# A change to a kernel

A Trainium2 kernel in raw Bass. Each change is traced through the code before it is run; then its result is given, and at the end why.

## The inputs

From the reference program:

~~~python
kernel_name = 'mk_hybrid_d1_jaxref_r8_cb97f6'
~~~

The reference program's inputs, by name, type and shape:

~~~text
L0_attn_a_x: float32 [8, 512, 128]
L0_attn_a_wq: float32 [128, 128]
L0_attn_a_bq: float32 [128]
L0_attn_a_wk: float32 [128, 128]
L0_attn_a_bk: float32 [128]
L0_attn_a_wv: float32 [128, 128]
L0_attn_a_bv: float32 [128]
L0_attn_a_wp: float32 [128, 128]
L0_attn_a_bp: float32 [128]
L0_attn_b_W_attn: float32 [128, 384]
L0_attn_b_b_attn: float32 [384]
L0_attn_b_W_proj: float32 [128, 128]
L0_attn_b_b_proj: float32 [128]
L0_ffn_Wq: float32 [128, 512]
L0_ffn_Wk: float32 [128, 512]
L0_ffn_Ws: float32 [128, 40]
L0_ffn_Wd: float32 [128, 40]
L0_ffn_Wv: float32 [5, 128, 64]
L0_ffn_Wo: float32 [5, 64, 128]
~~~

## The kernel

This version passes the check below. Parts that the changes do not touch are left out, as marked.

~~~python
import numpy as np
import concourse.bass as bass
from concourse import mybir
from contextlib import ExitStack
def attention_and_mixture(nc, x, wa, wp, ba, bv, bp, tab, wqk, wgv, wo, ident_in, mask_in, out):
    F32, BF = mybir.dt.float32, mybir.dt.bfloat16
    ALU, ACT, AX = mybir.AluOpType, mybir.ActivationFunctionType, mybir.AxisListType
    B, T, C = x.shape
    P = 128
    NT = T // P
    ROUNDS = wa.shape[0]
    UNITS = ROUNDS * B
    HEAD, LAST = 3, UNITS + 3
    EPS = 1e-5
    HA, DA = 16, C // 16
    GA = 4
    SA = HA // GA
# ... lines 18 to 23 left out
    HF, DF, E = 8, 64, wo.shape[0] // 64
    GF = 2
    SF = HF // GF
# ... lines 27 to 30 left out
    ZCH = [(0, 128), (128, 256), (256, NX)]
# ... lines 32 to 40 left out
    NA_B = len(BANKS_A1)
    NF_B = GF * NT
    ctx = ExitStack()
    with ctx:
        def sb(name, shape, dt=F32):
            return ctx.enter_context(nc.sbuf_tensor(name, shape, dt))
# ... lines 47 to 52 left out
        class Signal:
            def __init__(self, name, per, unit=1, times=UNITS):
                self.sem = ctx.enter_context(nc.semaphore(name))
                self.per, self.unit, self.times = per, unit, times
                self.first = per * unit
            def at(self, j, n, lag=0):
                value = j * self.first + ((1 - lag) * self.per + n) * self.unit
                return min(max(value, 0), (self.times + 1) * self.first) if isinstance(j, int) else value
        ident = sb("ident", [P, P])
# ... lines 62 to 72 left out
        xnT = sb("xnT", [C, T])
# ... lines 74 to 85 left out
        PT = sb("PT", [P, 2, NA_B, 512])
# ... lines 87 to 94 left out
        stage = sb("stage", [P, 2, PAIRS, T])
        maskf = stage[:, 0, 0, 0:P]
        Qb = sb("Qb", [P, PAIRS, T], BF)
        Kb = sb("Kb", [P, PAIRS, T], BF)
        QF = sb("QF", [DF + 1, HF, T])
# ... lines 100 to 121 stand in the diff
        Y = pb("Y")
# ... lines 123 to 145 stand in the diff
        BEFORE1 = [sum(N_BANKS[i % NS] for i in range(AHEAD, AHEAD + s)) for s in range(NS)]
        m0_filled = Signal("m0_filled", len(M0_USES), times=LAST)
        m0_drained = Signal("m0_drained", len(M0_USES), times=LAST)
# ... lines 149 to 153 left out
        exps_done = Signal("exps_done", N1, times=LAST)
        y_filled = Signal("y_filled", NS, times=LAST)
        y_copied = Signal("y_copied", NS, times=LAST)
        NSET = 6
# ... lines 158 to 164 stand in the diff
        xrF_loaded = Signal("xrF_loaded", 1, 16)
        resA_stored = Signal("resA_stored", 1, 16)
        resF_stored = Signal("resF_stored", 1, 16)
# ... lines 168 to 170 left out
        rowsF_in = Signal("rowsF_in", SF, 16)
# ... lines 172 to 174 left out
        varA_ready = Signal("varA_ready", 1)
        varF_ready = Signal("varF_ready", 1)
        rstdA_ready = Signal("rstdA_ready", 1)
        rstdF_ready = Signal("rstdF_ready", 1)
        xnA_ready = Signal("xnA_ready", 1)
        xnF_ready = Signal("xnF_ready", 1)
        rot_ready = Signal("rot_ready", 2)
        part0_ready = Signal("part0_ready", 2)
        rest1_ready = Signal("rest1_ready", 2)
        part1_ready = Signal("part1_ready", 2)
        part2_ready = Signal("part2_ready", 2)
        nmb_ready = Signal("nmb_ready", SA)
        masked = Signal("masked", SA * NA_B)
        cast_done = Signal("cast_done", 2 * PAIRS)
# ... lines 189 to 195 stand in the diff
        lnF_chain = Signal("lnF_chain", 2)
        outA_chain = Signal("outA_chain", 1)
# ... lines 198 to 205 stand in the diff
            return (m0_filled if use in M0_USES else m1_filled).sem
        def is_free(use):
            return (m0_drained if use in M0_USES else m1_drained).sem
        def filled(k, use, lag=0):
            uses, signal = (M0_USES, m0_filled) if use in M0_USES else (M1_USES, m1_filled)
            return signal.sem, signal.at(k, uses.index(use) + 1, lag)
        def drained(k, use, lag=0):
            uses, signal = (M0_USES, m0_drained) if use in M0_USES else (M1_USES, m1_drained)
            return signal.sem, signal.at(k, uses.index(use) + 1, lag)
        def free_for(k, use, lag=0):
# ... lines 216 to 218 left out
        def parts_of(j):
            return dict(a=0 <= j - 1 < UNITS, f=0 <= j - 2 < UNITS, f_end=0 <= j - 3 < UNITS, a_prep=0 <= j < UNITS,
                        f_prep=0 <= j - 1 < UNITS)
# ... lines 222 to 330 left out
        def _(pe):
# ... lines 332 to 336 left out
            def iteration(j, a, f, f_end, a_prep, f_prep):
# ... lines 338 to 444 left out
                def value_transposes(slot):
# ... lines 446 to 450 left out
                    t = bank(use)
                    for i in range(NT):
                        last = nc.tensor.transpose(t[:, i * P:(i + 1) * P], ySB[:, i * P:(i + 1) * P], ident[:, :])
                    last.then_inc(is_full(use), 1)
                def denominators(slot):
                    g = (slot - 1) % NS - SA
# ... lines 457 to 467 stand in the diff
                    use = f"denT{g}"
                    if not has_values(slot):
                        return skip(use)
                    pe.wait_ge(*drained(j, f"den{g}"))
                    pe.wait_ge(*free_for(j, use))
# ... lines 473 to 479 stand in the diff
                        return skip(use)
                    if use == "A xnT":
                        pe.wait_ge(xnA_ready.sem, xnA_ready.at(j, 1))
                    else:
                        pe.wait_ge(xnF_ready.sem, xnF_ready.at(j, 1, 1))
                    pe.wait_ge(*free_for(j, use))
                    t = bank(use)
                    for i in range(NT):
                        last = nc.tensor.transpose(t[:, i * P:(i + 1) * P], xn[:, i, :], ident[:, :])
                    last.then_inc(is_full(use), 1)
                def a_project(use):
# ... lines 491 to 499 left out
                def a_project_values():
                    if not a_prep:
                        return skip("A v")
                    pe.wait_ge(*free_for(j, "A v"))
                    t = bank("A v")
                    for i in range(NT):
                        last = nc.tensor.matmul(t[:, i * C:(i + 1) * C], xnT[:, i * P:(i + 1) * P], wa_s[:, 4, :],
                                                start=True, stop=True)
                    last.then_inc(is_full("A v"), 1)
# ... lines 509 to 540 left out
                def f_gates(i):
                    use = f"F gate{i}"
                    if not f_prep:
                        return skip(use)
                    pe.wait_ge(*free_for(j, use))
                    t = bank(use)
                    nc.tensor.matmul(t[:, 0:NG + NX], xnT[:, i * P:(i + 1) * P], wgv_s[:, :],
                                     start=True, stop=True).then_inc(is_full(use), 1)
                def z_transposes(c):
# ... lines 550 to 558 left out
                    for i in range(NT):
                        zi = Z[:, i, :, :].rearrange("p e d -> p (e d)")
                        last = nc.tensor.transpose(t[0:hi - lo, i * P:(i + 1) * P], zi[:, lo:hi], ident[:, :])
                    last.then_inc(is_full(use), 1)
                def f_output():
# ... lines 564 to 569 left out
                    for i in range(NT):
                        for c, (lo, hi) in enumerate(ZCH):
                            last = nc.tensor.matmul(t[:, i * C:(i + 1) * C], ZT[0:hi - lo, c, i * P:(i + 1) * P],
                                                    wo_s[0:hi - lo, c, :], start=(c == 0), stop=(c == 2))
                    last.then_inc(is_full("F out"), 1)
                for slot in range(NS):
                    for b in range(STEPS):
                        if b < N_BANKS[slot]:
                            pass2(slot, b)
                        if b < N_BANKS[(slot + AHEAD) % NS]:
                            pass1(slot, b)
# ... lines 581 to 627 stand in the diff
                iteration(j, **ALL)
            for j in range(UNITS, LAST):
                iteration(j, **parts_of(j))
        @block.scalar
        def _(act):
            for s in (exps_done, y_copied, part0_ready, part1_ready, sig_e):
                act.sem_inc(s.sem, s.first)
            act.wait_ge(consts_loaded.sem, 16 * NSET)
            nc.scalar.activation(identb[:, :], ident[:, :], ACT.Copy).then_inc(consts_cast.sem, 1)
            nc.scalar.activation(maskb[:, :], maskf, ACT.Copy).then_inc(consts_cast.sem, 1)
            def iteration(j, a, f, f_end, a_prep, f_prep):
                def drain(use, dst, src):
                    act.wait_ge(*filled(j, use))
                    nc.scalar.activation(dst, src, ACT.Copy).then_inc(is_free(use), 1)
                def exps(slot, b):
# ... lines 643 to 651 stand in the diff
                def rows(group):
                    if not (a_prep if group == 0 else a if group < SA else f):
                        return
                    t = bank(f"rows{group}")
                    if group < SA:
                        act.wait_ge(rowsA_in.sem, rowsA_in.at(j, 2 * group, 1 if group else 0))
                        drain(f"rows{group}", mrowA[:, :], t[:, :].bitcast(BF)[0:2 * GA * NT, 0:P])
# ... lines 659 to 661 left out
                def part0(qk):
                    act.wait_ge(rot_ready.sem, rot_ready.at(j, qk + 1))
                    if qk == 0:
                        act.wait_ge(scattered.sem, scattered.at(j, 0))
                    nc.scalar.activation(parts[:, qk, 0, :], rot, ACT.Copy).then_inc(part0_ready.sem, 1)
                def part1(qk):
                    act.wait_ge(rest1_ready.sem, rest1_ready.at(j, qk + 1))
                    nc.scalar.activation(parts[:, qk, 1, :], rot2, ACT.Copy).then_inc(part1_ready.sem, 1)
                def f_stage(p):
                    if p == 0:
                        act.wait_ge(qf_in.sem, qf_in.at(j, 4, 2))
                    for i, use in enumerate((f"F q{p}", f"F k{p}")):
                        drain(use, stage[:, i, p, :], bank(use)[:, :])
                def f_gates(i):
                    use = f"F gate{i}"
                    if i == 0:
                        act.wait_ge(v_mult.sem, v_mult.at(j, v_mult.per, 2))
                    act.wait_ge(*filled(j, use))
                    nc.scalar.activation(gate[:, i, :, :].rearrange("p g e -> p (g e)"), bank(use)[:, 0:NG], ACT.Copy)
                    nc.scalar.activation(xv[:, i, :], bank(use)[:, NG:NG + NX], ACT.Copy).then_inc(is_free(use), 1)
                for slot in range(NS):
                    for b in range(STEPS):
# ... lines 684 to 729 stand in the diff
                                                 ACT.Exp, scale=-1.0).then_inc(sig_e.sem, 1)
            for j in range(HEAD):
# ... lines 732 to 737 left out
        def _(dve):
            for s in (m0_drained, m1_drained, s1_drained, resA_ready, resF_ready, varA_ready, varF_ready, xnA_ready,
                      xnF_ready, nmb_ready, cast_done, v_mult, z_mult, lnA_chain, lnF_chain, outA_chain, maxA_chain,
                      normA_chain, pick_chain, mix_chain):
                dve.sem_inc(s.sem, s.first)
            nc.vector.memset(Qs[:, :, :], 0.0).then_inc(dve_init.sem, 1)
            nc.vector.memset(Ks[:, :, :], 0.0).then_inc(dve_init.sem, 1)
            nc.vector.memset(Y[:, :], 0.0).then_inc(dve_init.sem, 1)
            nc.vector.memset(Vs[:, :, :, :], 1.0).then_inc(dve_init.sem, 1)
# ... lines 747 to 758 stand in the diff
                    dve.wait_ge(chain.sem, chain.at(j, 1, lag))
                    apart(dve)
                    for i in range(NT):
                        last = nc.vector.bn_aggr(mv[:, i, :], stats[:, i, :])
# ... lines 763 to 768 stand in the diff
                                                       ALU.subtract, ALU.mult)
                    last.then_inc(xn_ready.sem, 1)
                def rotate(qk, half):
                    use = (("A q", "A qp"), ("A k", "A kp"))[qk][half]
# ... lines 773 to 780 left out
                def a_values():
                    dve.wait_ge(y_filled.sem, y_filled.at(j, SA + 1))
                    dve.wait_ge(*filled(j, "A v"))
                    nc.vector.tensor_tensor(
                        Vs[:, :, :, 0:DA], bank("A v")[:, :].rearrange("p (t h d) -> p t h d", t=NT, h=HA),
                        bv_s[:, :].rearrange("p (h d) -> p h d", h=HA).unsqueeze(1).broadcast_to([P, NT, HA, DA]),
                        ALU.add).then_inc(is_free("A v"), 1)
# ... lines 788 to 826 left out
                def a_output():
# ... lines 828 to 833 left out
                    dve.wait_ge(*filled(j, "A out"))
                    flat = res[:, :, :].rearrange("p t c -> p (t c)")
                    nc.vector.tensor_tensor(flat, bank("A out")[:, :], flat, ALU.add).then_inc(resA_ready.sem, 1)
                    dve.wait_ge(resA_ready.sem, resA_ready.at(j, 1, 1))
                    dve.sem_inc(is_free("A out"), 1)
                def f_cast(p):
# ... lines 840 to 913 stand in the diff
                    dve.wait_ge(*filled(j, "F out"))
                    nc.vector.tensor_tensor(res[:, :, :].rearrange("p t c -> p (t c)"), bank("F out")[:, :],
                                            xr[:, :, :].rearrange("p t c -> p (t c)"), ALU.add).then_inc(resF_ready.sem, 1)
                    dve.wait_ge(resF_ready.sem, resF_ready.at(j, 1, 3))
                    dve.sem_inc(is_free("F out"), 1)
                for slot in range(NS):
                    nxt = (slot + 1) % NS
                    if nxt < SA and (a if nxt else a_prep):
                        split_maxima(nxt, 1 if nxt else 0)
                    for b in range(STEPS):
# ... lines 924 to 955 stand in the diff
                iteration(j, **ALL)
            for j in range(UNITS, LAST):
# ... lines 958 to 965 stand in the diff
                def mask(slot, b):
                    pool.wait_ge(exps_done.sem, exps_done.at(j, BEFORE2[slot] + b + 1))
                    apart(pool)
                    for h, kt, col in BANKS_A2[b]:
                        v = PT[:, slot % 2, b, col:col + P]
                        last = nc.gpsimd.affine_select(out=v, in_=v, compare_op=ALU.is_ge, fill=0.0, base=0,
                                                       pattern=[[1, P]], channel_multiplier=-1)
                    last.then_inc(masked.sem, 1)
                def rot_sum(qk):
                    for use in (("A q", "A qp"), ("A k", "A kp"))[qk]:
                        pool.wait_ge(*drained(j, use))
                    nc.gpsimd.tensor_tensor(rot, rot, rot2, ALU.add).then_inc(rot_ready.sem, 1)
                def rest1(qk):
                    pool.wait_ge(part0_ready.sem, part0_ready.at(j, qk + 1))
                    nc.gpsimd.tensor_tensor(rot2, rot, parts[:, qk, 0, :], ALU.subtract).then_inc(rest1_ready.sem, 1)
                def part2(qk):
# ... lines 982 to 1057 stand in the diff
                iteration(j, **ALL)
            for j in range(UNITS, LAST):
                iteration(j, **parts_of(j))
def kernel(L0_attn_a_x, L0_attn_a_wq, L0_attn_a_bq, L0_attn_a_wk, L0_attn_a_bk, L0_attn_a_wv, L0_attn_a_bv, L0_attn_a_wp,
# ... lines 1062 to 1066 left out
    B, T, C = x.shape
# ... lines 1068 to 1089 left out
    E, _, DH = Wv.shape
# ... lines 1091 to 1113 left out
~~~

## The check

Each version is built for the chip and then run in the instruction-level simulator with its race detector on. The run must end, and the outputs must be finite and agree with the reference within bounds. A version can fail by a data race, a semaphore race, a deadlock, NaN or inf, wrong values, a read of memory that it has not written, or a refusal by the build. The simulator fills memory that was never written with NaN and refuses most reads of bytes that still belong to an earlier tile.

## Change 1, to the kernel above

~~~diff
--- before.py
+++ after.py
@@ -100,22 +100,25 @@
         KF = sb("KF", [DF + 1, HF, T])
         gate = sb("gate", [P, NT, 2 * HF, E])
         xv = sb("xv", [P, NT, NX])
-        cmp_ = sb("cmp", [P, NT * 2 * HF, E, E], BF)
         pick = sb("pick", [P, NT, 2 * HF, E])
         wv_s = sb("wv_s", [P, NT, HF, E])
         Vf = sb("Vf", [P, NT, HF, DF])
         nmaxF = sb("nmaxF", [P, HF, NT])
         mrowF = sb("mrowF", [GF * NT, P])
-        ksum = sb("ksum", [P, GF, T])
-        rot, rot2 = ksum[:, 0, :], ksum[:, 1, :]
+        rotated = sb("rotated", [P, 2, T])
+        rot, rot2 = rotated[:, 0, :], rotated[:, 1, :]
+        cmp_ = rotated[:, :, :].rearrange("p a t -> p (a t)").bitcast(BF)[:, 0:NT * 2 * HF * E * E].rearrange(
+            "p (g a b) -> p g a b", a=E, b=E)
         ones = sb("ones", [P, 32])
-        dSB = sb("dSB", [2 * 32, T])
+        dSB = sb("dSB", [P, T])
+        denF = sb("denF", [P, NT, GF])
         recF = sb("recF", [P, NT, GF])
         wz = sb("wz", [P, NT, GF, E])
         Z = sb("Z", [P, NT, E, DF])
-        ztmp = sb("ztmp", [P, NT, E, DF])
-        vtmp = ztmp[:, :, :, :].rearrange("p t e d -> p (t e d)")[:, 0:2 * HF * DF].rearrange(
-            "p (j h d) -> p j h d", j=2, h=HF)
+        ztmp = sb("ztmp", [P, 2, NT, E, DF])
+        VBUF = 4
+        vtmp = ztmp[:, :, :, :, :].rearrange("p b t e d -> p (b t e d)")[:, 0:VBUF * HF * DF].rearrange(
+            "p (j h d) -> p j h d", j=VBUF, h=HF)
         ZT = stage[:, 0, 0:3, :]
         S1 = [pb("S1a"), pb("S1b"), pb("S1c")]
         S2 = [pb("S2a"), pb("S2b")]
@@ -123,23 +126,25 @@
         M0, M1 = pb("M0"), pb("M1")
         M0_USES = ["rows1", "den3", "denT3",
                    "rows2", "ZT0", "ZT2",
-                   "A xnT", "rows3", "A qp",
-                   "A kp", "rows4",
+                   "rows3", "A xnT", "A qp",
+                   "rows4", "A kp",
                    "rows5",
-                   "A yNT", "rows6", "den0", "denT0",
-                   "rows7", "den1", "F xnT", "denT1", "F k0", "F k1",
-                   "F k2", "F k3", "rows0", "den2", "F gate1", "denT2", "F gate3"]
+                   "rows6", "A yNT", "den0", "denT0",
+                   "rows7", "F xnT", "den1", "F k0", "denT1",
+                   "rows0", "F k1", "F k2", "F k3", "F gate1", "den2", "F gate3", "denT2"]
         M1_USES = ["YT7",
                    "ZT1", "F out", "YT0",
                    "A q", "YT1",
                    "A k", "YT2",
                    "YT3",
-                   "A out", "A v", "YT4",
-                   "F q0", "YT5", "F q1",
-                   "F q2", "F q3", "F gate0", "F gate2", "YT6"]
+                   "A v", "A out", "YT4",
+                   "F q0", "YT5",
+                   "F q1", "F q2", "F q3", "F gate0", "F gate2", "YT6"]
         N_BANKS = [NA_B] * SA + [NF_B] * SF
         NS = SA + SF
         STEPS = NA_B
+        V_STEPS = [(s, b) for s, bs in ((2, (0, 1, 2, 3, 4, 7, 8)), (3, (0, 1, 2, 3, 6, 7, 8)), (4, (0, 1, 2, 3, 4, 5)))
+                   for b in bs]
         N1 = sum(N_BANKS)
         AHEAD = 2
         BEFORE2 = [sum(N_BANKS[:s]) for s in range(NS)]
@@ -158,7 +163,7 @@
         consts_loaded = Signal("consts_loaded", NSET, 16)
         x_copied = Signal("x_copied", B, 16)
         consts_cast = Signal("consts_cast", 2)
-        dve_init = Signal("dve_init", 9)
+        dve_init = Signal("dve_init", 8)
         xlA_loaded = Signal("xlA_loaded", 1, 16)
         xlF_loaded = Signal("xlF_loaded", 1, 16)
         xrA_loaded = Signal("xrA_loaded", 3, 16)
@@ -189,7 +194,6 @@
         sig_e = Signal("sig_e", 1)
         v_mult = Signal("v_mult", NT * E)
         v_acc = Signal("v_acc", NT * (E - 1))
-        ksum_done = Signal("ksum_done", GF * SF)
         z_mult = Signal("z_mult", HF)
         z_acc = Signal("z_acc", HF - 1)
         lnA_chain = Signal("lnA_chain", 2)
@@ -198,8 +202,7 @@
         maxA_chain = Signal("maxA_chain", SA)
         normA_chain = Signal("normA_chain", SA)
         pick_chain = Signal("pick_chain", 6)
-        mix_chain = Signal("mix_chain", SF)
-        ksum_chain = Signal("ksum_chain", GF * SF * 2)
+        mix_chain = Signal("mix_chain", 2 * SF)
         def bank(use):
             return M0 if use in M0_USES else M1
         def is_full(use):
@@ -457,11 +460,13 @@
                     use = f"den{g}"
                     if not has_values(slot):
                         return skip(use)
-                    pe.wait_ge(ksum_done.sem, ksum_done.at(j, GF * (g + 1), 3 if slot == 0 else 2))
                     pe.wait_ge(*free_for(j, use))
                     t = bank(use)
-                    for h in range(GF):
-                        last = nc.tensor.matmul(t[32 * h:32 * h + 32, :], ones[:, :], ksum[:, h, :], start=True, stop=True)
+                    for kt in range(NT):
+                        for h in range(GF):
+                            lo = 32 * (2 * h + kt % 2)
+                            last = nc.tensor.matmul(t[lo:lo + 32, :], ones[:, :], PT[:, (SA + g) % 2, NT * h + kt, :],
+                                                    start=(kt < 2), stop=(kt >= 2), tile_position=(0, lo))
                     last.then_inc(is_full(use), 1)
                 def denominator_transposes(slot):
                     g = (slot - 1) % NS - SA
@@ -473,7 +478,7 @@
                     apart(pe)
                     t = bank(use)
                     for i in range(NT):
-                        last = nc.tensor.transpose(t[:, i * P:i * P + 64], dSB[:, i * P:(i + 1) * P], ident[0:64, 0:64])
+                        last = nc.tensor.transpose(t[:, i * P:(i + 1) * P], dSB[:, i * P:(i + 1) * P], ident[:, :])
                     last.then_inc(is_full(use), 1)
                 def xn_transposes(use, has):
                     if not has:
@@ -581,47 +586,46 @@
                         if b % 2 == 1 and b < 2 * NT:
                             values(slot, b // 2)
                         at = (slot, b)
-                        if at == (2, 1):
+                        if b == 2:
+                            rows((slot + 1) % NS)
+                        if at == (2, 3):
                             xn_transposes("A xnT", a_prep)
-                        if at == (3, 1):
+                        if at == (2, 5):
+                            a_project("A q")
+                        if at == (2, 6):
+                            a_project("A qp")
+                        if at == (3, 3):
                             a_project("A k")
-                        if at == (3, 2):
                             a_project("A kp")
-                        if at == (5, 2):
+                        if at == (5, 1):
+                            a_project_values()
+                        if at == (5, 4):
                             a_y_transposes()
-                        if slot == 7 and b in (1, 2):
-                            f_project(b + 1)
-                        if b == 3:
-                            rows((slot + 1) % NS)
-                        if at == (2, 4):
-                            a_project("A q")
-                        if b == 5 and slot in (0, 5, 6, 7):
-                            denominators(slot)
-                        if at == (2, 5):
-                            a_project("A qp")
                         if at == (5, 6):
                             a_output()
-                        if at == (6, 6):
+                        if at == (6, 5):
                             xn_transposes("F xnT", f_prep)
-                        if at == (1, 6):
+                        if at in ((6, 8), (7, 3), (7, 4), (7, 5)):
+                            f_project(((6, 8), (7, 3), (7, 4), (7, 5)).index(at))
+                        if at == (7, 6):
+                            f_gates(0)
+                            f_gates(1)
+                        if b == 7 and slot in (0, 5, 6, 7):
+                            denominators(slot)
+                        if at == (7, 8):
+                            f_gates(2)
+                            f_gates(3)
+                        if at == (1, 5):
                             z_transposes(0)
                             z_transposes(1)
+                        if at == (1, 6):
+                            z_transposes(2)
                         if at == (1, 7):
-                            z_transposes(2)
-                        if at == (1, 8):
                             f_output()
-                        if b == 8 and slot in (0, 5, 6, 7):
-                            denominator_transposes(slot)
-                        if at == (5, 8):
-                            a_project_values()
-                        if at == (6, 8):
-                            f_project(0)
-                        if slot == 7 and b >= 5 and b < 9:
-                            f_gates(b - 5)
                         if b == 9:
                             value_transposes(slot)
-                        if at == (6, 9):
-                            f_project(1)
+                            if slot in (0, 5, 6, 7):
+                                denominator_transposes(slot)
             for j in range(HEAD):
                 iteration(j, **parts_of(j))
             with pe.Fori(HEAD, UNITS) as j:
@@ -643,9 +647,6 @@
                     n = BEFORE2[slot] + b + 1
                     if b == 0:
                         act.wait_ge(y_filled.sem, y_filled.at(j, slot))
-                        if slot in (0, 1, 6, 7):
-                            g = (slot - 2) % NS - SA
-                            act.wait_ge(ksum_done.sem, ksum_done.at(j, GF * (g + 1), 3 if slot < 2 else 2))
                     act.wait_ge(s2_filled.sem, s2_filled.at(j, n))
                     nc.scalar.activation(PT[:, slot % 2, b, :], S2[(n - 1) % len(S2)][:, :], ACT.Exp,
                                          scale=SCALE_A if slot < SA else SCALE_F).then_inc(exps_done.sem, 1)
@@ -684,46 +685,43 @@
                         if b < N_BANKS[slot] and (a if slot < SA else f):
                             exps(slot, b)
                         at = (slot, b)
-                        if at == (2, 1) and a_prep:
+                        if b == 3:
+                            rows((slot + 1) % NS)
+                        if b == 8 and (f_end if slot == 0 else f if slot > 4 else False):
+                            use = f"den{(slot - 1) % NS - SA}"
+                            drain(use, dSB[:, :], bank(use)[:, :])
+                        if at == (2, 4) and a_prep:
                             act.wait_ge(*filled(j, "A v", 1))
                             act.wait_ge(*filled(j, "F gate3", 1))
                             drain("A xnT", xnT[:, :], bank("A xnT")[:, :])
-                        if at == (5, 3) and a:
+                        if at in ((2, 8), (3, 7)) and a_prep:
+                            part0(slot - 2)
+                        if at in ((3, 0), (3, 9)) and a_prep:
+                            part1(b // 9)
+                        if at == (5, 5) and a:
                             drain("A yNT", yT[:, :], bank("A yNT")[:, :])
-                        if slot == 7 and b in (1, 2) and f_prep:
-                            f_stage(b + 1)
-                        if b == 4:
-                            rows((slot + 1) % NS)
-                        if b == 6 and (f_end if slot == 0 else f if slot > 4 else False):
-                            use = f"den{(slot - 1) % NS - SA}"
-                            drain(use, dSB[:, :], bank(use)[0:64, :])
                         if at == (6, 6) and f_prep:
                             act.wait_ge(*filled(j, "A v"))
                             drain("F xnT", xnT[:, :], bank("F xnT")[:, :])
-                        if slot == 1 and b in (6, 7) and f_end:
-                            for c in ((0, 1), (2,))[b - 6]:
+                        if at in ((6, 8), (7, 3), (7, 4), (7, 5)) and f_prep:
+                            f_stage(((6, 8), (7, 3), (7, 4), (7, 5)).index(at))
+                        if at == (7, 6) and f_prep:
+                            f_gates(0)
+                            f_gates(1)
+                        if at == (7, 8) and f_prep:
+                            f_gates(2)
+                            f_gates(3)
+                        if slot == 1 and b in (5, 6) and f_end:
+                            for c in ((0, 1), (2,))[b - 5]:
                                 lo, hi = ZCH[c]
                                 if c == 0:
                                     act.wait_ge(qf_in.sem, qf_in.at(j, 4, 2))
                                 drain(f"ZT{c}", ZT[0:hi - lo, c, :], bank(f"ZT{c}")[0:hi - lo, :])
-                        if at == (2, 8) and a_prep:
-                            part0(0)
-                        if at == (3, 0) and a_prep:
-                            part1(0)
-                        if at == (3, 5) and a_prep:
-                            part0(1)
-                        if at == (3, 8) and a_prep:
-                            part1(1)
                         if b == 8 and (f_end if slot == 0 else a if slot <= SA else f):
                             act.wait_ge(y_filled.sem, y_filled.at(j, slot + 1))
                             nc.scalar.activation(ySB[:, :], Y[:, :], ACT.Copy).then_inc(y_copied.sem, 1)
-                        if at == (6, 8) and f_prep:
-                            f_stage(0)
-                        if slot == 7 and 5 <= b < 9 and f_prep:
-                            f_gates(b - 5)
-                        if at == (6, 9) and f_prep:
-                            f_stage(1)
                         if at == (7, 9) and f_prep:
+                            act.wait_ge(*drained(j, "F gate2"))
                             act.wait_ge(*drained(j, "F gate3"))
                             nc.scalar.activation(wv_s[:, :, :, :].rearrange("p t h e -> p t (h e)"),
                                                  gate[:, :, 0:HF, :].rearrange("p t h e -> p t (h e)"),
@@ -747,12 +745,11 @@
             nc.vector.memset(KF[DF:DF + 1, :, :], 1.0).then_inc(dve_init.sem, 1)
             nc.vector.memset(ones[:, :], 1.0).then_inc(dve_init.sem, 1)
             nc.vector.memset(minus_half[:, :], -0.5).then_inc(dve_init.sem, 1)
-            nc.vector.memset(cmp_[:, :, :, :], 0.0).then_inc(dve_init.sem, 1)
             dve.wait_ge(dve_init.sem, 2)
             nc.vector.memset(Ks[ROWS_P1:ROWS_P2, :, :], 1.0).then_inc(dve_init.sem, 1)
             dve.wait_ge(dve_init.sem, dve_init.per)
             def iteration(j, a, f, f_end, a_prep, f_prep):
-                def normalise(chain, var_ready, rstd_ready, xn_ready, lag):
+                def variances(chain, var_ready, lag):
                     for i in range(NT):
                         last = nc.vector.bn_stats(stats[:, i, :], xl[:, i, :])
                     last.then_inc(chain.sem, 1)
@@ -763,6 +760,7 @@
                     last.then_inc(chain.sem, 1)
                     dve.wait_ge(chain.sem, chain.at(j, 2, lag))
                     nc.vector.tensor_scalar(var_eps[:, :], mv[:, :, 1], EPS, None, ALU.add).then_inc(var_ready.sem, 1)
+                def normalise(rstd_ready, xn_ready, lag):
                     dve.wait_ge(rstd_ready.sem, rstd_ready.at(j, 1, lag))
                     for i in range(NT):
                         last = nc.vector.tensor_scalar(xn[:, i, :], xl[:, i, :], mv[:, i, 0:1], rstd[:, i:i + 1],
@@ -840,74 +838,81 @@
                     for i, dst in enumerate((Qb, Kb)):
                         dve.wait_ge(*drained(j, (f"F q{p}", f"F k{p}")[i]))
                         nc.vector.tensor_copy(dst[:, p, :], stage[:, i, p, :]).then_inc(cast_done.sem, 1)
-                def f_pick():
+                def f_compare():
                     dve.wait_ge(*drained(j, "F gate2", 1))
                     dve.wait_ge(*drained(j, "F gate3", 1))
                     gl = gate[:, :, :, :].rearrange("p t g e -> p (t g) e")
                     n_gl = NT * 2 * HF
                     for e in range(E):
-                        if e:
-                            last = nc.vector.tensor_tensor(cmp_[:, :, 0:e, e], gl[:, :, e:e + 1].broadcast_to([P, n_gl, e]),
-                                                           gl[:, :, 0:e], ALU.is_gt)
+                        last = nc.vector.tensor_tensor(cmp_[:, :, 0:e + 1, e], gl[:, :, e:e + 1].broadcast_to([P, n_gl, e + 1]),
+                                                       gl[:, :, 0:e + 1], ALU.is_gt)
                         if e < E - 1:
                             last = nc.vector.tensor_tensor(cmp_[:, :, e + 1:E, e],
                                                            gl[:, :, e:e + 1].broadcast_to([P, n_gl, E - 1 - e]),
                                                            gl[:, :, e + 1:E], ALU.is_ge)
                     last.then_inc(pick_chain.sem, 1)
+                def f_count():
                     dve.wait_ge(pick_chain.sem, pick_chain.at(j, 1, 2))
                     pk = pick[:, :, :, :].rearrange("p t g e -> p (t g) e")
                     nc.vector.tensor_reduce(pk, cmp_[:, :, :, :], AX.X, ALU.add).then_inc(pick_chain.sem, 1)
+                def f_pick():
                     dve.wait_ge(pick_chain.sem, pick_chain.at(j, 2, 2))
+                    pk = pick[:, :, :, :].rearrange("p t g e -> p (t g) e")
                     nc.vector.tensor_scalar(pk, pk, 1.5, None, ALU.is_lt).then_inc(pick_chain.sem, 1)
-                    dve.wait_ge(sig_e.sem, sig_e.at(j, 1, 2))
+                def f_sigmoid(step):
                     wv2 = wv_s[:, :, :, :].rearrange("p t h e -> p (t h e)")
-                    nc.vector.tensor_scalar(wv2, wv2, 1.0, None, ALU.add).then_inc(pick_chain.sem, 1)
-                    dve.wait_ge(pick_chain.sem, pick_chain.at(j, 4, 2))
-                    nc.vector.reciprocal(wv2, wv2).then_inc(pick_chain.sem, 1)
-                    dve.wait_ge(pick_chain.sem, pick_chain.at(j, 5, 2))
-                    nc.vector.tensor_tensor(wv_s[:, :, :, :].rearrange("p t h e -> p t (h e)"),
-                                            wv_s[:, :, :, :].rearrange("p t h e -> p t (h e)"),
-                                            pick[:, :, 0:HF, :].rearrange("p t h e -> p t (h e)"),
-                                            ALU.mult).then_inc(pick_chain.sem, 1)
-                def f_value_products(i):
-                    if i == 0:
+                    if step == 0:
+                        dve.wait_ge(sig_e.sem, sig_e.at(j, 1, 2))
+                        nc.vector.tensor_scalar(wv2, wv2, 1.0, None, ALU.add).then_inc(pick_chain.sem, 1)
+                    if step == 1:
+                        dve.wait_ge(pick_chain.sem, pick_chain.at(j, 4, 2))
+                        nc.vector.reciprocal(wv2, wv2).then_inc(pick_chain.sem, 1)
+                    if step == 2:
+                        dve.wait_ge(pick_chain.sem, pick_chain.at(j, 5, 2))
+                        nc.vector.tensor_tensor(wv_s[:, :, :, :].rearrange("p t h e -> p t (h e)"),
+                                                wv_s[:, :, :, :].rearrange("p t h e -> p t (h e)"),
+                                                pick[:, :, 0:HF, :].rearrange("p t h e -> p t (h e)"),
+                                                ALU.mult).then_inc(pick_chain.sem, 1)
+                def f_value_product(i, e):
+                    if i == 0 and e == 0:
                         dve.wait_ge(pick_chain.sem, pick_chain.at(j, 6, 2))
                         dve.wait_ge(y_filled.sem, y_filled.at(j, 1))
                         dve.wait_ge(z_acc.sem, z_acc.at(j, HF - 1, 3))
-                    for e in range(E):
-                        n = i * (E - 1) + e
-                        if e and n > 2:
-                            dve.wait_ge(v_acc.sem, v_acc.at(j, n - 2, 2))
-                        nc.vector.tensor_tensor(
-                            vtmp[:, n % 2, :, :] if e else Vf[:, i, :, :],
-                            xv[:, i:i + 1, e * DF:(e + 1) * DF].broadcast_to([P, HF, DF]),
-                            wv_s[:, i, :, e:e + 1].broadcast_to([P, HF, DF]), ALU.mult).then_inc(v_mult.sem, 1)
+                    n = i * (E - 1) + e
+                    if e and n > VBUF:
+                        dve.wait_ge(v_acc.sem, v_acc.at(j, n - VBUF, 2))
+                    nc.vector.tensor_tensor(
+                        vtmp[:, n % VBUF, :, :] if e else Vf[:, i, :, :],
+                        xv[:, i:i + 1, e * DF:(e + 1) * DF].broadcast_to([P, HF, DF]),
+                        wv_s[:, i, :, e:e + 1].broadcast_to([P, HF, DF]), ALU.mult).then_inc(v_mult.sem, 1)
                 def f_mix_weights(slot):
-                    g = (slot - 1) % NS - SA
+                    g, lag = (slot - 1) % NS - SA, 3 if slot == 0 else 2
                     dve.wait_ge(*filled(j, f"denT{g}"))
-                    v = bank(f"denT{g}")[:, :].rearrange("p (t h r) -> p t h r", t=NT, h=4)
-                    nc.vector.reciprocal(recF[:, :, :], v[:, :, 0:GF, 0]).then_inc(is_free(f"denT{g}"), 1)
+                    v = bank(f"denT{g}")[:, :].rearrange("p (t h k r) -> p t h k r", t=NT, h=GF, k=2)
+                    nc.vector.tensor_reduce(denF[:, :, :], v[:, :, :, :, 0], AX.X, ALU.add).then_inc(is_free(f"denT{g}"), 1)
                     dve.wait_ge(*drained(j, f"denT{g}"))
+                    nc.vector.reciprocal(recF[:, :, :], denF[:, :, :]).then_inc(mix_chain.sem, 1)
+                    dve.wait_ge(mix_chain.sem, mix_chain.at(j, 2 * g + 1, lag))
                     nc.vector.tensor_tensor(wz[:, :, :, :], pick[:, :, HF + GF * g:HF + GF * g + GF, :],
                                             recF[:, :, :].unsqueeze(3).broadcast_to([P, NT, GF, E]),
                                             ALU.mult).then_inc(mix_chain.sem, 1)
-                def f_mix(slot):
-                    g, lag = (slot - 1) % NS - SA, 3 if slot == 0 else 2
-                    dve.wait_ge(mix_chain.sem, mix_chain.at(j, g + 1, lag))
-                    dve.wait_ge(*filled(j, f"YT{SA + g}"))
+                def f_mix(g, h, lag):
+                    if h == 0:
+                        dve.wait_ge(mix_chain.sem, mix_chain.at(j, 2 * g + 2, lag))
+                        dve.wait_ge(*filled(j, f"YT{SA + g}"))
                     y = bank(f"YT{SA + g}")[:, :].rearrange("p (t h d) -> p t h d", t=NT, h=GF)
-                    for h in range(GF):
-                        hh = GF * g + h
-                        if hh == 1:
-                            dve.wait_ge(v_acc.sem, v_acc.at(j, v_acc.per, lag))
-                        if hh > 1:
-                            dve.wait_ge(z_acc.sem, z_acc.at(j, hh - 1, lag))
-                        nc.vector.tensor_tensor((ztmp if hh else Z)[:, :, :, :],
-                                                y[:, :, h:h + 1, :].broadcast_to([P, NT, E, DF]),
-                                                wz[:, :, h, :].unsqueeze(3).broadcast_to([P, NT, E, DF]),
-                                                ALU.mult).then_inc(z_mult.sem, 1)
-                    dve.wait_ge(z_mult.sem, z_mult.at(j, GF * g + GF, lag))
-                    dve.sem_inc(is_free(f"YT{SA + g}"), 1)
+                    hh = GF * g + h
+                    if hh == 1:
+                        dve.wait_ge(v_acc.sem, v_acc.at(j, v_acc.per, lag))
+                    if hh > 2:
+                        dve.wait_ge(z_acc.sem, z_acc.at(j, hh - 2, lag))
+                    nc.vector.tensor_tensor(ztmp[:, hh % 2, :, :, :] if hh else Z[:, :, :, :],
+                                            y[:, :, h:h + 1, :].broadcast_to([P, NT, E, DF]),
+                                            wz[:, :, h, :].unsqueeze(3).broadcast_to([P, NT, E, DF]),
+                                            ALU.mult).then_inc(z_mult.sem, 1)
+                    if h == GF - 1:
+                        dve.wait_ge(z_mult.sem, z_mult.at(j, GF * g + GF, lag))
+                        dve.sem_inc(is_free(f"YT{SA + g}"), 1)
                 def f_output():
                     dve.wait_ge(xrF_loaded.sem, xrF_loaded.at(j, 1, 3))
                     dve.wait_ge(resA_stored.sem, resA_stored.at(j, 1, 2))
@@ -924,32 +929,46 @@
                         if b < N_BANKS[(slot + AHEAD) % NS] and (a if slot < 2 else f if slot < 6 else a_prep):
                             maxima(slot, b)
                         at = (slot, b)
-                        if at == (1, 1) and f:
-                            f_pick()
-                        if at == (1, 5) and a_prep:
+                        if b == 1 and slot in (0, 1, 6, 7) and (f if slot > 1 else f_end):
+                            f_mix((slot - 2) % NS - SA, 1, 3 if slot < 2 else 2)
+                        if at == (1, 6) and a_prep:
                             dve.wait_ge(xlA_loaded.sem, xlA_loaded.at(j, 1))
-                            normalise(lnA_chain, varA_ready, rstdA_ready, xnA_ready, 0)
-                        if at == (1, 8) and f_end:
-                            f_output()
-                        if at in ((1, 9), (2, 3), (2, 9), (3, 5)) and f:
-                            f_value_products(((1, 9), (2, 3), (2, 9), (3, 5)).index(at))
-                        if a_prep and at in ((2, 4), (2, 5), (3, 1), (3, 2)):
-                            rotate(*divmod(((2, 4), (2, 5), (3, 1), (3, 2)).index(at), 2))
+                            variances(lnA_chain, varA_ready, 0)
+                        if at == (1, 8) and a_prep:
+                            normalise(rstdA_ready, xnA_ready, 0)
+                        if at in ((2, 5), (2, 6), (3, 4), (3, 5)) and a_prep:
+                            rotate(*divmod(((2, 5), (2, 6), (3, 4), (3, 5)).index(at), 2))
+                        if at == (5, 2) and a_prep:
+                            a_values()
                         if at == (5, 7) and a:
                             a_output()
-                        if at == (5, 8) and a_prep:
-                            a_values()
+                        if at == (0, 3) and f:
+                            f_compare()
+                        if at == (1, 2) and f:
+                            f_count()
+                        if at == (1, 3) and f:
+                            f_pick()
+                            f_sigmoid(0)
+                        if at == (1, 4) and f:
+                            f_sigmoid(1)
+                        if at == (1, 5) and f:
+                            f_sigmoid(2)
+                        if at in V_STEPS and f:
+                            f_value_product(*divmod(V_STEPS.index(at), E))
+                        if at == (1, 7) and f_end:
+                            f_output()
+                        if at == (6, 2) and f_prep:
+                            dve.wait_ge(xlF_loaded.sem, xlF_loaded.at(j, 1, 1))
+                            variances(lnF_chain, varF_ready, 1)
                         if at == (6, 4) and f_prep:
-                            dve.wait_ge(xlF_loaded.sem, xlF_loaded.at(j, 1, 1))
-                            normalise(lnF_chain, varF_ready, rstdF_ready, xnF_ready, 1)
-                        if slot == 7 and 4 <= b < 8 and f_prep:
-                            f_cast(b - 4)
-                        if b == 8 and slot in (0, 5, 6, 7) and (f if slot else f_end):
-                            f_mix_weights(slot)
-                        if b == 9 and slot in (0, 5, 6, 7) and (f if slot else f_end):
-                            f_mix(slot)
+                            normalise(rstdF_ready, xnF_ready, 1)
+                        if at in ((7, 2), (7, 5), (7, 6), (7, 7)) and f_prep:
+                            f_cast(((7, 2), (7, 5), (7, 6), (7, 7)).index(at))
                         if b == 9 and 1 <= slot <= SA and a:
                             a_norm(slot - 1)
+                        if b == 9 and slot in (0, 5, 6, 7) and (f if slot else f_end):
+                            f_mix_weights(slot)
+                            f_mix((slot - 1) % NS - SA, 0, 2 if slot else 3)
             for j in range(HEAD):
                 iteration(j, **parts_of(j))
             with dve.Fori(HEAD, UNITS) as j:
@@ -958,8 +977,7 @@
                 iteration(j, **parts_of(j))
         @block.gpsimd
         def _(pool):
-            for s in (rstdA_ready, rstdF_ready, rot_ready, rest1_ready, part2_ready, masked, v_acc, ksum_done, z_acc,
-                      ksum_chain):
+            for s in (rstdA_ready, rstdF_ready, rot_ready, rest1_ready, part2_ready, masked, v_acc, z_acc):
                 pool.sem_inc(s.sem, s.first)
             pool.wait_ge(dve_init.sem, dve_init.per)
             def iteration(j, a, f, f_end, a_prep, f_prep):
@@ -982,76 +1000,46 @@
                     pool.wait_ge(part1_ready.sem, part1_ready.at(j, qk + 1))
                     nc.gpsimd.tensor_tensor(parts[:, qk, 2, :], rot2, parts[:, qk, 1, :],
                                             ALU.subtract).then_inc(part2_ready.sem, 1)
-                def f_value_sums(i):
-                    for e in range(1, E):
-                        n = i * (E - 1) + e
-                        pool.wait_ge(v_mult.sem, v_mult.at(j, i * E + e + 1, 2))
-                        if n > 1:
-                            pool.wait_ge(v_acc.sem, v_acc.at(j, n - 1, 2))
-                        nc.gpsimd.tensor_tensor(Vf[:, i, :, :], Vf[:, i, :, :], vtmp[:, n % 2, :, :],
-                                                ALU.add).then_inc(v_acc.sem, 1)
-                def key_sums(slot, h):
-                    g = slot - SA
-                    pool.wait_ge(exps_done.sem, exps_done.at(j, BEFORE2[slot] + NT * (h + 1)))
-                    if g:
-                        pool.wait_ge(*filled(j, f"den{g - 1}"))
-                    else:
-                        pool.wait_ge(*filled(j, "den3"))
-                    pt = PT[:, slot % 2, NT * h:NT * h + NT, :]
-                    for i in (1, 2, 3):
-                        ins = nc.gpsimd.tensor_tensor(ksum[:, h, :], pt[:, 0, :] if i == 1 else ksum[:, h, :],
-                                                      pt[:, i, :], ALU.add)
-                        if i < 3:
-                            ins.then_inc(ksum_chain.sem, 1)
-                            pool.wait_ge(ksum_chain.sem, ksum_chain.at(j, 2 * (GF * g + h) + i, 2))
-                        else:
-                            ins.then_inc(ksum_done.sem, 1)
-                def f_mix(slot):
-                    g, lag = (slot - 1) % NS - SA, 3 if slot in (0, 7) else 2
-                    for h in range(GF):
-                        hh = GF * g + h
-                        if hh:
-                            pool.wait_ge(z_mult.sem, z_mult.at(j, hh + 1, lag))
-                            if hh > 1:
-                                pool.wait_ge(z_acc.sem, z_acc.at(j, hh - 1, lag))
-                            nc.gpsimd.tensor_tensor(Z[:, :, :, :], Z[:, :, :, :], ztmp[:, :, :, :],
-                                                    ALU.add).then_inc(z_acc.sem, 1)
+                def f_value_sum(i, e):
+                    if e == 0:
+                        return
+                    n = i * (E - 1) + e
+                    pool.wait_ge(v_mult.sem, v_mult.at(j, i * E + e + 1, 2))
+                    if n > 1:
+                        pool.wait_ge(v_acc.sem, v_acc.at(j, n - 1, 2))
+                    nc.gpsimd.tensor_tensor(Vf[:, i, :, :], Vf[:, i, :, :], vtmp[:, n % VBUF, :, :],
+                                            ALU.add).then_inc(v_acc.sem, 1)
+                def f_mix(g, h, lag):
+                    hh = GF * g + h
+                    if hh:
+                        pool.wait_ge(z_mult.sem, z_mult.at(j, hh + 1, lag))
+                        if hh > 1:
+                            pool.wait_ge(z_acc.sem, z_acc.at(j, hh - 1, lag))
+                        nc.gpsimd.tensor_tensor(Z[:, :, :, :], Z[:, :, :, :], ztmp[:, hh % 2, :, :, :],
+                                                ALU.add).then_inc(z_acc.sem, 1)
                 for slot in range(NS):
                     for b in range(STEPS):
                         if slot < SA and a:
                             mask(slot, b)
                         at = (slot, b)
-                        if at == (1, 1) and f_end:
-                            f_mix(0)
-                        if at == (1, 5) and a_prep:
+                        if b in (0, 2) and slot in (0, 1, 6, 7) and (f if slot > 1 else f_end):
+                            f_mix((slot - 2) % NS - SA, b // 2, 3 if slot < 2 else 2)
+                        if at == (1, 6) and a_prep:
                             pool.wait_ge(varA_ready.sem, varA_ready.at(j, 1))
                             nc.gpsimd.tensor_tensor(rstd[:, :], var_eps[:, :], minus_half[:, :],
                                                     ALU.pow).then_inc(rstdA_ready.sem, 1)
-                        if at in ((1, 9), (2, 3), (2, 9), (3, 5)) and f:
-                            f_value_sums(((1, 9), (2, 3), (2, 9), (3, 5)).index(at))
-                        if a_prep:
-                            if at == (2, 6):
-                                rot_sum(0)
-                            if at == (2, 9):
-                                rest1(0)
-                            if at == (3, 1):
-                                part2(0)
-                            if at == (3, 3):
-                                rot_sum(1)
-                            if at == (3, 6):
-                                rest1(1)
-                            if at == (3, 9):
-                                part2(1)
-                        if f and slot in (6, 7) and b == 1:
-                            f_mix(slot - 1)
-                        if at == (6, 4) and f_prep:
+                        if at in ((2, 6), (3, 5)) and a_prep:
+                            rot_sum(slot - 2)
+                        if at in ((2, 8), (3, 7)) and a_prep:
+                            rest1(slot - 2)
+                        if at in ((3, 0), (3, 9)) and a_prep:
+                            part2(b // 9)
+                        if at in V_STEPS and f:
+                            f_value_sum(*divmod(V_STEPS.index(at), E))
+                        if at == (6, 2) and f_prep:
                             pool.wait_ge(varF_ready.sem, varF_ready.at(j, 1, 1))
                             nc.gpsimd.tensor_tensor(rstd[:, :], var_eps[:, :], minus_half[:, :],
                                                     ALU.pow).then_inc(rstdF_ready.sem, 1)
-                        if slot >= SA and f and b in (5, 8):
-                            key_sums(slot, (b - 5) // 3)
-                        if at == (0, 1) and f_end:
-                            f_mix(7)
             for j in range(HEAD):
                 iteration(j, **parts_of(j))
             with pool.Fori(HEAD, UNITS) as j:
~~~

### Trace

1. Hunks in order.
   - Buffers: `cmp_` becomes a BF view of `rotated`. `ksum` goes, `dSB` grows to 128 partitions, `denF` is new, `ztmp` has two buffers, `vtmp` has four.
   - Tables: `M0_USES`/`M1_USES` are reordered, and `V_STEPS` is new.
   - Signals: `dve_init` goes 9 to 8, the ksum signals go, `mix_chain` gets 2*SF.
   - PE: den matmuls read `PT` in four column tiles, denT is full width, the schedule moves.
   - Act: the `ksum_done` wait goes, the schedule moves.
   - DVE: the memset of `cmp_` goes; normalise, pick, product and mix are split.
   - Pool: key sums go, sums and mixes are split.

2. Shapes. T=512 and NT=4 follow from the banks, and E=5 fits `V_STEPS` (7+7+6=20=NT*E). `cmp_` needs 4*16*25=1600 bf16 of the 2048 in `rotated`. `vtmp` is 4*8*64=2048 floats of ztmp's 2560. SBUF: cmp −3200, ztmp +5120, denF +32, a net of +1952 bytes per partition. The total cannot be formed.

3. The counters index by list position, so does PE issue in list order?
   - Slot 0: rows1, den3, YT7, denT3.
   - Slot 1: rows2, ZT0, ZT1, ZT2, F out, YT0.
   - Slot 2: rows3, A xnT, A q, A qp, YT1.
   - Slot 3: rows4, A k, A kp, YT2. Slot 4: rows5, YT3.
   - Slot 5: A v, rows6, A yNT, A out, den0, YT4, denT0.
   - Slot 6: rows7, F xnT, den1, F q0, F k0, YT5, denT1.
   - Slot 7: rows0, q1/k1, q2/k2, q3/k3, gate0, gate1, den2, gate2, gate3, YT6, denT2.
   Split by bank, each sequence equals its list.

4. Can the drains starve PE? Act at (6,8) drains den1 before `f_stage(0)`, as F k0 follows den1. Act at (7,8) drains den2 before gate3. YT4 is freed by DVE at (6,1), before F q0 at (6,8). YT5 is freed at (7,1), before F q1 at (7,3). YT6 is freed at (0,1) of the next iteration, before YT7; YT7 at (1,1), before ZT1 at (1,5). A v is drained at (5,2), before A out at (5,6). No cycle appears.

5. `dve_init`: Qs, Ks, Y, Vs, KF, ones, minus_half and Ks rows make 8. Does removing the zero fill leave a diagonal unwritten? `cmp_[:, :, 0:e + 1, e]` now includes it, and `is_gt` of a value with itself gives 0. Entries above get `is_ge`. All 25 are written.

6. `cmp_` against `rot`/`rot2`. The write at (0,3) follows iteration j-1's Pool `part2(1)` at (3,9), the last reader of `rot2`. Pool's later rstdF `pow` at (6,2) increments `rstdF_ready`, which DVE awaits in `normalise` at (6,4). Pool is not a barrier between cores, but each core serves the same partitions in order and completion needs all eight, so `part2` has finished. Act's `part1(1)` read precedes it through `part1_ready`. In the other direction, `f_count` reads at (1,2), and `f_pick` waits for `pick_chain` 2 before rotate at (2,5). At j=2, the first f, j-1=1 has f_prep, so the chain holds.

7. Gates at (0,3): waits on gate2 (M1) and gate3 (M0) with lag 1 also cover gate0 and gate1, earlier in the same counters. `gate` and `xv` are rewritten at (7,6) after `v_mult.at(j, v_mult.per, 2)`, that is j*20, exactly the units up to j-2. `pick` is rewritten at (1,2), after the read at (0,9), whose `mix_chain` increment DVE awaited.

8. Denominators. h=0 uses partitions 0 and 32, h=1 uses 64 and 96. kt 0,1 start; kt 2,3 stop. The Trainium skill's PSUM page says a start clears only its bank × written quadrants, so four open groups in four quadrants do not disturb each other. Column tiles may share a bank. Operands are [128,32] and [128,512], output [32,512] at a start partition equal to the tile column: legal. All 128 rows of `dSB` are written. Transposed columns are (h,k,r), as `"p (t h k r)"` reads; 4*2*2*32=512. Summing k restores four key tiles.

9. `PT` reads without the `ksum_done` wait. At slot 6, act's exps write parity 0, and den0 read parity 0 at (5,7). `y_filled.at(j, 6)` comes from values issued before den0, so it alone does not cover den0. Is that a race? Act at (5,8) drains den0 after `filled`, which comes on the last den matmul; the Trainium skill's TensorE page has matmuls complete in program order. Slots 7, 0 and 1 close the same way via (6,8), (7,8) and (0,8), with f/f_end matching. The data being read: values(slot,3), issued just before, consumed the previous slot's exps, and pass2 reuses two S2 banks only after them; those exact wait lines are left out.

10. `dSB` reuse: the next den's filled follows the previous denT in PE order. `denF`: the reduce increments `is_free`, DVE waits `drained`, then the reciprocal. `recF` to `wz` waits for 2g+1, the product waits for 2g+2. At slot 0, lag 3 gives (j-2)*8+7 and +8; the running count is (j-2)*8+6. Exact.

11. `ztmp`. hh=1 waits for all `v_acc`, so the vtmp alias is dead before buffers 1 and 0 are taken. hh=2 has no z_acc wait; buffer 0's former reader, hh=6 of the previous unit, was awaited by `z_acc.at(j, HF - 1, 3)` in the first product. hh=3 waits 1, hh=4 waits 2, hh=7 waits 5. Pool's adds are at (6,2), (7,0) and (0,2), each earlier than the wait. Z is overwritten at (5,9) after F out was read at (1,7).

12. `vtmp`: n runs 1..16; n=5 waits for v_acc 1, n=16 waits for 12, the same buffer each time. Pool awaits `v_mult` i*5+e+1: n=1 waits 2, n=16 waits 20. `Vf` is finished at (4,5), before slot 5 values; PE's wait on it is not printed.

13. Rotation: DVE (2,5),(2,6), pool sum (2,6), act part0 (2,8), rest1 (2,8), part1 and part2 (3,0), then rotate(1) at (3,4). It is acyclic. The rotate guard is left out and unchanged.

14. `a_values` at (5,2) awaits `y_filled` 5, the slot 4 values, which are the last to read the old Vs. F xnT overwrites `xnT` after `filled(j, "A v")`. Between variances at (1,6) and normalise at (1,8) DVE runs only `maxima` and `f_output`; the printed lines of the latter leave `mv` and `xl` alone. The sync queue's program is left out.

15. Weighing: no fault follows from printed lines. The riskiest access is the PE read of `PT` for den; act's `drain(use, dSB[:, :], bank(use)[:, :])` before the next exps closes it. The remaining doubt is SBUF space and unseen DMA order. The forecast is a pass.

Verdict before the run: it passes the check (chance of passing: 82 in 100).

### Result

The version passed the check.

## Why change 1 passed

A near version deadlocked:

~~~text
DeadlockException: Deadlock detected!
simulate(): machine quiescent with 24 timeline(s) still parked — deadlock:
  core 0 I-1976: parked on SemWait { wait: SyncWait { sync_type: semaphore, id: 105, ant_name: Some("m0_drained"), wait_mode: sem_ge_imm, wait_value: Some(106), wait_reg: None }, receive_overhead_ns: 29 }
  core 0 I-251: parked on SemWait { wait: SyncWait { sync_type: semaphore, id: 105, ant_name: Some("m0_drained"), wait_mode: sem_ge_imm, wait_value: Some(109), wait_reg: None }, receive_overhead_ns: 0 }
[cut]
~~~

From that version to this one:

~~~diff
--- before.py
+++ after.py
@@ -688,4 +688,7 @@
                         if b == 3:
                             rows((slot + 1) % NS)
+                        if b == 8 and (f_end if slot == 0 else f if slot > 4 else False):
+                            use = f"den{(slot - 1) % NS - SA}"
+                            drain(use, dSB[:, :], bank(use)[:, :])
                         if at == (2, 4) and a_prep:
                             act.wait_ge(*filled(j, "A v", 1))
@@ -706,7 +709,4 @@
                             f_gates(0)
                             f_gates(1)
-                        if b == 8 and (f_end if slot == 0 else f if slot > 4 else False):
-                            use = f"den{(slot - 1) % NS - SA}"
-                            drain(use, dSB[:, :], bank(use)[:, :])
                         if at == (7, 8) and f_prep:
                             f_gates(2)
~~~

The easiest place to break it was the M0 order `"F xnT", "den1", "F k0"`. The PE may fill F k0 only once den1 is drained, and `f_stage(0)` on the scalar queue waits for F k0 to be filled. Both den1's drain and `f_stage(0)` sit at (6, 8), so the drain must come first. This version has `drain(use, dSB[:, :], bank(use)[:, :])` under `if b == 8` ahead of the line that calls `f_stage`.

The near version had it after `f_stage` and `f_gates(0)`/`f_gates(1)`. There the scalar queue waited for F k0 while the den1 drain stood behind it, and the PE waited for that drain.

The message fits. M0 has 29 uses, den1 is the 19th, and `at` gives 2\*29 + 29 + 19 = 106 at j=2, the first trip with `f` true. The wait on `m0_drained` for 106 is therefore den1's drain. I-1976 is likely the PE before F k0, since the body of `free_for` is left out. The value 109 is the 22nd use, rows0; its waiter is not printed.

The rule comes from the code: queues run their waits in program order and a single bank is handed on in list order. At (7, 8) the same order puts den2's drain ahead of F gate3.

The trace in hindsight. The forecast was right. Step 4 decided it: "Act at (6,8) drains den1 before `f_stage(0)`, as F k0 follows den1" is exactly what the near version violates, and step 3's list order supports it. Step 15 named the `PT` read as riskiest, a separate hazard that its quoted drain also closes. Steps 9 (S2 bank waits), 12 (PE's wait on `Vf`), 13 (the rotate guard) and 14 (the sync program) rested partly on left-out lines. The pass settles, for the simulator, the open SBUF total and the unseen DMA order of step 15. The chip was not run.

To carry over. When uses of a single shared PSUM bank are reordered, compare the fill order on the PE with the drain order inside each step of the draining queue: a drain placed behind a wait for the bank's next use deadlocks.
